# A change to a kernel

A Trainium2 kernel in raw Bass. Each change is traced through the code before it is run; then its result is given, and at the end why.

## The inputs

From the reference program:

~~~python
kernel_name = 'mk_seq_preln_d1_jaxref_r8_da3bb0'
~~~

The reference program's inputs, by name, type and shape:

~~~text
L0_attn_x: float32 [8, 512, 128]
L0_attn_Wq: float32 [128, 128]
L0_attn_bq: float32 [128]
L0_attn_Wk: float32 [128, 128]
L0_attn_bk: float32 [128]
L0_attn_Wv: float32 [128, 128]
L0_attn_bv: float32 [128]
L0_attn_Wo: float32 [128, 128]
L0_attn_bo: float32 [128]
L0_ffn_Wg_s: float32 [256, 128]
L0_ffn_Wu_s: float32 [256, 128]
L0_ffn_Wd_s: float32 [128, 256]
L0_ffn_Wg: float32 [8, 256, 128]
L0_ffn_Wu: float32 [8, 256, 128]
L0_ffn_Wd: float32 [8, 128, 256]
L0_ffn_Wr: float32 [8, 128]
L0_ffn_rb: float32 [8]
~~~

## The kernel

This version passes the check below. Parts that the changes do not touch are left out, as marked.

~~~python
from contextlib import ExitStack
import numpy as np
import concourse.bass as bass
from concourse import mybir
ALU = mybir.AluOpType
ACT = mybir.ActivationFunctionType
AX = mybir.AxisListType
F32 = mybir.dt.float32
F16 = mybir.dt.float16
U32 = mybir.dt.uint32
I32 = mybir.dt.int32
P = 128
ROWS, SEQ, DM = 8, 512, 128
HEADS, DK = 16, 8
GROUPS, PER = 4, 4
TT = SEQ // P
EXP, HID, CH = 9, 256, 2
ROUTED = EXP - 1
PAD = ROUTED + 6
EPS = 1e-5
GRID = 128.0
MAGIC_K, MAGIC_Q = 1.5 * 2.0 ** 15, 2.0 ** 15
KSCALE = 8.0
QSCALE = (GRID / KSCALE) * 30.0 / (np.sqrt(DK) * 2.0 * np.pi)
SIN_SCALE = -float(np.nextafter(np.float32(2.0 * np.pi / GRID), np.float32(0.0)))
PAIRS = HEADS // 2
SUM_ROW, BACK_ROW = 24, 25
def two_halves(hi, lo):
    bits = np.array([lo, hi], np.float16).view(np.float32)
    return float(bits[0])
TWO_MAGIC_Q = two_halves(MAGIC_Q, MAGIC_Q)
TWO_MAGIC_K = two_halves(MAGIC_K, MAGIC_K)
TWO_BACK_K = -two_halves(-MAGIC_K, -MAGIC_K)
XSCALE, WSCALE = 256.0, 64.0
HSCALE = 16.0
UNSCALE = 1.0 / (XSCALE * WSCALE)
DOWN_UNSCALE = 1.0 / (HSCALE * WSCALE)
WCOLS = 2 * HID + CH * DM
TO_WHOLE = 1.5 * 2.0 ** 23
SLOTS = 2 * GROUPS * TT
UNITS = SLOTS // 2
RING = 4
LAG = 4
LAST_SUMS = {0: 14, 2: 15}
TAIL = ROWS * SLOTS
TAIL_SUMS = {0: 14, 1: 15}
S_XT1, S_COPYX1, S_Q, S_SCALEQ, S_K, S_SCALEK, S_V = 1, 2, 3, 4, 8, 9, 11
S_QHI, S_QLO, S_KHI, S_PLACEV, S_KLO, S_KNEG = 5, 6, 10, 13, 16, 17
S_STOREQ, S_LOADQ, S_STOREK, S_LOADK = 7, 12, 18, 23
S_STATS1, S_AGGR1, S_POW1, S_APPLY1, S_ADDBO = 27, 28, 28, 29, 31
S_COPYO, S_OUT, S_RES, S_STATS2, S_AGGR2, S_POW2, S_APPLY2, S_XHI, S_XLO = 3, 6, 7, 8, 9, 9, 11, 14, 15
S_XT2, S_COPYX2, S_ROUTE, S_LOGIT, S_TANH, S_TOP, S_CHOOSE = 16, 17, 19, 20, 20, 21, 22
S_PREFIX, S_DISPATCH, S_SCATTER = 23, 24, 27
E_COPYO, E_OUT, E_RES, E_POW2, E_APPLY2, E_XS = 1, 3, 3, 4, 5, 5
E_XT2, E_COPYX2, E_ROUTE, E_LOGIT, E_TANH, E_TOP = 9, 9, 11, 11, 11, 12
E_TILES = 12
PREP_FIRST, PREP_EVERY = 12, 4
ROUTE_GROUPS = [(0, 1), (2, 3), (4, 5), (6,)]
DENSE = 7
GROUP_OF = {j: g for g, rows in enumerate(ROUTE_GROUPS) for j in rows}
GTILES = [2 * TT * len(rows) + ROUTED - 1 for rows in ROUTE_GROUPS]
MAXT = max(GTILES)
MAXN = TT * max(len(rows) for rows in ROUTE_GROUPS)
XT, HR, HB, YR = 5, 5, 6, 6
BATCH = 6
BANKS = 3
def token_tile(g, j, t):
    return MAXN - TT * len(ROUTE_GROUPS[g]) + TT * ROUTE_GROUPS[g].index(j) + t
def scatter_slot(g, k):
    return SLOTS * (ROUTE_GROUPS[g][-1] + 1) + S_SCATTER + k
SCATTERS = [2 * TT * len(rows) for rows in ROUTE_GROUPS]
SHARED, SPARSE, FULL = "shared", "sparse", "full"
def plan():
    shared = [(SLOTS * (j + 1) + S_COPYX2 + 3, (SHARED, j, t, None)) for j in range(ROWS - 1) for t in range(TT)]
    sparse = [(scatter_slot(g, SCATTERS[g]) + 6, (SPARSE, g, i, None)) for g in range(len(ROUTE_GROUPS)) for i in range(GTILES[g])]
    tiles, slots = [], []
    for a in range(SLOTS + 1, TAIL, 2):
        urgent = shared and a >= SLOTS * (shared[0][1][1] + 2) + 24
        queue = shared if urgent else sparse if sparse and sparse[0][0] <= a else shared
        if queue and queue[0][0] <= a:
            tiles.append(queue.pop(0)[1])
            slots.append(a)
    late = [tile for _, tile in shared]
    dense = [(SHARED, DENSE, t, None) for t in range(TT)] + [(FULL, DENSE, t, e) for e in range(ROUTED) for t in range(TT)]
    a = TAIL
    while sparse or late or dense:
        ready = sparse and sparse[0][0] <= a
        if late and not (ready and (a - TAIL) % 2):
            tiles.append(late.pop(0))
            slots.append(a)
        elif a >= TAIL + E_TILES and dense and not (ready and (a - TAIL) % 2):
            tiles.append(dense.pop(0))
            slots.append(a)
        elif ready:
            tiles.append(sparse.pop(0)[1])
            slots.append(a)
        a += 1
    return tiles, slots
TILES, GU_SLOT = plan()
NT = len(TILES)
def down_slots():
    out = []
    for a in GU_SLOT:
        a = a + 6 if a < TAIL - 2 else a + 4
        out.append(max(a, out[-1]) if out else a)
    return out
D_SLOT = down_slots()
HID_SLOT = [a + 1 if a < TAIL else a for a in GU_SLOT]
ROUTED_TILES = [i for i, tile in enumerate(TILES) if tile[0] == SPARSE]
RANK = {i: r for r, i in enumerate(ROUTED_TILES)}
D_MAIN = sum(a < TAIL + 2 for a in D_SLOT)
GU_MAIN = sum(a < TAIL + 2 for a in GU_SLOT)
LAST_TILE = {}
for _i, _tile in enumerate(TILES):
    LAST_TILE[_tile[:2]] = _i
END = D_SLOT[-1] + 1
def batches():
    return [(g, a, min(a + BATCH, GTILES[g])) for g in range(len(ROUTE_GROUPS)) for a in range(0, GTILES[g], BATCH)]
BATCHES = batches()
def row_slots():
    out = []
    for r, i in enumerate(ROUTED_TILES):
        g = TILES[i][1]
        a = scatter_slot(g, SCATTERS[g]) + 1
        if r >= XT:
            a = max(a, GU_SLOT[ROUTED_TILES[r - XT]] + 1)
        out.append(max(a, out[-1]) if out else a)
    return out
ROW_SLOT = row_slots()
Y_SLOT = [D_SLOT[i] + 1 for i in ROUTED_TILES]
LAST_RANK = [RANK[LAST_TILE[SPARSE, g]] for g in range(len(ROUTE_GROUPS))]
# ... lines 132 to 143 left out
GATHER_SLOT = gather_slots()
GATHERS_BEFORE = [sum(SCATTERS[:g]) for g in range(len(ROUTE_GROUPS))]
def combine_slot(g, row):
    return GATHER_SLOT[g][2 * TT * (row + 1) - 1] + 3
END = max(END, combine_slot(len(ROUTE_GROUPS) - 1, 0) + 3)
def at(slots):
    found = {}
    for i, a in enumerate(slots):
        found.setdefault(a, []).append(i)
    return found
GU_AT, D_AT, HID_AT = at(GU_SLOT), at(D_SLOT), at(HID_SLOT)
ROWS_AT, Y_AT = at(ROW_SLOT), at(Y_SLOT)
BATCH_AT = at([GU_SLOT[TILES.index((SPARSE, g, first, None))] - 1 for g, first, _ in BATCHES])
for _j in range(ROWS - 1):
    assert _j + 2 >= ROWS or GU_SLOT[LAST_TILE[SHARED, _j]] < SLOTS * (_j + 3) + S_XT2
def scatters_at(a):
    return [(g, k // (2 * TT), k // 2 % TT, k % 2) for g in range(len(ROUTE_GROUPS))
            for k in [a - scatter_slot(g, 0)] if 0 <= k < SCATTERS[g]]
def gathers_at(a):
    return [(g, k // (2 * TT), k // 2 % TT, k % 2) for g in range(len(ROUTE_GROUPS))
            for k, slot in enumerate(GATHER_SLOT[g]) if slot == a]
def combines_at(a):
    return [(g, row) for g, rows in enumerate(ROUTE_GROUPS) for row in range(len(rows)) if combine_slot(g, row) == a]
def combined_rows(g, row):
    return sum(len(rows) for rows in ROUTE_GROUPS[:g]) + row + 1
def prep_at(a):
    e, off = divmod(a - PREP_FIRST, PREP_EVERY)
    return e if 0 <= e < EXP and off == 0 else None
def sine_attention_moe_kernel(nc, x, wq, bq, wk, bk, wv, bv, wo, bo, wgu, wd, wr, rb, ident, out):
    with ExitStack() as ctx:
        def sb(name, shape, dt=F32):
            return ctx.enter_context(nc.sbuf_tensor(name, shape, dt))
        def ps(name, shape):
            return ctx.enter_context(nc.psum_tensor(name, shape, F32))
        def sem(name):
            return ctx.enter_context(nc.semaphore(name))
        def sems(name, n):
            return [sem(f"{name}{i}") for i in range(n)]
        def dram(name, shape, dt):
            return nc.dram_tensor(name, shape, dt, kind="Internal").ap()
# ... lines 184 to 209 left out
        x_pack = [sb(f"x_pack{i}", [P, TT, 2 * DM], F16) for i in range(4)]
        x2_t = [sb(f"x2_t{i}", [P, 2 * SEQ], F16) for i in range(2)]
# ... lines 212 to 223 left out
        top8, wanted = sb("top8", [P, TT, 8]), sb("wanted", [P, TT, 8])
        mask = [sb(f"mask{i}", [P, MAXN + 1, ROUTED], F16) for i in range(2)]
        weight = [sb(f"weight{i}", [P, MAXN, ROUTED]) for i in range(2)]
        place = [[sb(f"place{i}{c}", [P, MAXN], U32) for c in "ab"] for i in range(len(ROUTE_GROUPS))]
# ... lines 228 to 230 left out
        scan = [sb(f"scan{i}", [P, 2 * ROUTED]) for i in range(4)]
        before = sb("before", [P, ROUTED])
        pos, chosen = sb("pos", [P, MAXN, ROUTED]), sb("chosen", [P, MAXN, ROUTED])
        far, both = sb("far", [P, MAXN]), sb("both", [P, MAXN])
        is_far, far_w, near_w = (sb(n, [P, MAXN, ROUTED]) for n in ("is_far", "far_w", "near_w"))
        tile_no, started, passed = sb("tile_no", [P, MAXT]), sb("started", [P, MAXT, ROUTED]), sb("passed", [P, MAXT])
        lane = sb("lane", [P, P])
        q_three, k_three = (dram(n, (P, 3, SEQ), F16) for n in ("q_three", "k_three"))
        q_four, k_four = (dram(n, (P, 4, SEQ), F16) for n in ("q_four", "k_four"))
        x_sorted = [dram(f"x_sorted{i}", (MAXT * P, 2 * DM), F16) for i in range(2)]
        y_sorted = [dram(f"y_sorted{i}", (MAXT * P, DM), F32) for i in range(2)]
        ld_x0, ld_x1, ld_x, ld_id, ld_qk, ld_wv, ld_small, ld_wo, ld_r = (
            sem(n) for n in ("ld_x0", "ld_x1", "ld_x", "ld_id", "ld_qk", "ld_wv", "ld_small", "ld_wo", "ld_r"))
        zeroed, lanes, consts, table_step = sem("zeroed"), sem("lanes"), sem("consts"), sem("table_step")
        magic_step, magic_rows, bias_ready = sem("magic_step"), sem("magic_rows"), sem("bias_ready")
        staged, w_hi_ready, w_split = sems("staged", 2), sem("w_hi_ready"), sem("w_split")
        stats_done, mv_done, var_ready, rstd_ready = (
            sems(n, 2) for n in ("stats_done", "mv_done", "var_ready", "rstd_ready"))
        xn_ready, xs_ready, x_hi_ready, pack_ready = (sem(n) for n in ("xn_ready", "xs_ready", "x_hi_ready", "pack_ready"))
        res_ready = sem("res_ready")
        xt1_done, xt_ready = sem("xt1_done"), sem("xt_ready")
        q_done, k_done, v_done = sem("q_done"), sem("k_done"), sem("v_done")
        qf_ready, kf_ready, v_ready = sem("qf_ready"), sem("kf_ready"), sem("v_ready")
        q_hi_ready, k_hi_ready = sem("q_hi_ready"), sem("k_hi_ready")
        q_split, k_split, k_negated = sem("q_split"), sem("k_split"), sem("k_negated")
        q_stored, k_stored = sem("q_stored"), sem("k_stored")
        q_first, k_first, q_loaded, k_loaded = sem("q_first"), sem("k_first"), sem("q_loaded"), sem("k_loaded")
        scored, sined, summed = sem("scored"), sem("sined"), sem("summed")
        o_ready, y_done, x1_done = sem("o_ready"), sem("y_done"), sem("x1_done")
        xt2_done, x2t_ready = sem("xt2_done"), sem("x2t_ready")
        r_done, logit_ready, tanh_ready = sem("r_done"), sem("logit_ready"), sem("tanh_ready")
        top_step, mask_ready, weight_ready = sem("top_step"), sem("mask_ready"), sem("weight_ready")
        ranked, pos_ready, place_step, places_ready, experts_ready, shares_ready = (
            sem(n) for n in ("ranked", "pos_ready", "place_step", "places_ready", "experts_ready", "shares_ready"))
        cleared, scattered, gathered = sem("cleared"), sem("scattered"), sems("gathered", 2)
        xt_loaded, y_stored = sems("xt_loaded", XT), sems("y_stored", YR)
        gu_done, gate_ready, hid_ready, hid_hi_ready, hid_lo_ready, down_done, d_read = (
            sem(n) for n in ("gu_done", "gate_ready", "hid_ready", "hid_hi_ready", "hid_lo_ready", "down_done", "d_read"))
        half_summed, combined, out_stored = sem("half_summed"), sem("combined"), sem("out_stored")
        def x_row(b):
            return x_all[:, b * TT * DM:(b + 1) * TT * DM]
        def x_tile(b, t):
            return x_all[:, (b * TT + t) * DM:(b * TT + t + 1) * DM]
        block = ctx.enter_context(nc.Block())
        def gu_bank(i):
            return g_banks[i % BANKS] if i >= GU_MAIN else g_ps[:, :]
        def d_bank(i):
            return (d_banks[i % BANKS] if i >= D_MAIN else d_ps[:, :])[:, 0:DM]
        def weights_of(e, first, end):
            at = (ROUTED if e == 0 else e - 1) * 2 * WCOLS
            return w_all[:, at + first:at + end]
        def scattered_by(g):
            return 16 * (GATHERS_BEFORE[g] + SCATTERS[g])
        @block.sync
        def _(sync):
            x_tiles = x.rearrange("b (t p) d -> p b t d", p=P)
            out_rows = out.rearrange("b (t p) d -> p b t d", p=P)
            def load_x(b, loaded):
                sync.dma_start(x_row(b).rearrange("p (t d) -> p t d", t=TT), x_tiles[:, b]).then_inc(loaded, 16)
            def store_k(n):
                sync.wait_ge(k_split, n + 1)
                sync.dma_start(k_three[:, 0:2], k_parts[:, :, :]).then_inc(k_stored, 16)
                sync.dma_start(k_three[:, 2:3], k_parts[:, 0:1, :]).then_inc(k_stored, 16)
                sync.wait_ge(k_negated, n + 1)
                sync.dma_start(k_four[:, 0:2], k_minus[:, :, :]).then_inc(k_stored, 16)
                sync.dma_start(k_four[:, 2:4], k_minus[:, :, :]).then_inc(k_stored, 16)
            def store_q(n):
                sync.wait_ge(q_split, n + 1)
                if n == 1:
                    sync.wait_ge(q_first, 64)
                    sync.wait_ge(q_loaded, 64)
                hi, lo = (q_parts[:, i:i + 1, :] for i in range(2))
                sync.dma_start(q_four[:, 0:2], hi.broadcast_to([P, 2, SEQ])).then_inc(q_stored, 16)
                sync.dma_start(q_four[:, 2:4], lo.broadcast_to([P, 2, SEQ])).then_inc(q_stored, 16)
                sync.dma_start(q_three[:, 0:2], hi.broadcast_to([P, 2, SEQ])).then_inc(q_stored, 16)
                sync.dma_start(q_three[:, 2:3], lo).then_inc(q_stored, 16)
            def load_heads(tile, three, four, pairs, loaded):
                for i in range(2):
                    for row, n, store in ((0, 3, three), (32, 4, four)):
                        heads = store.rearrange("(j i d) g t -> i (d g) j t", j=PAIRS, i=2)
                        row += 64 * i
                        sync.dma_start(tile[row:row + DK * n, pairs, :], heads[i][:, pairs, :]).then_inc(loaded, 16)
            def load_queries(n):
                sync.wait_ge(q_stored, 64 * n + 64)
                load_heads(queries[n % 2], q_three, q_four, slice(0, PAIRS), q_loaded)
            def load_keys(n):
                sync.wait_ge(k_stored, 64 * n + 64)
                load_heads(keys[n % 2], k_three, k_four, slice(0, PAIRS), k_loaded)
            def stage_weights(e):
                if e >= 2:
                    sync.wait_ge(w_split, e - 1)
                mine = stage[e % 2]
                sync.dma_start(mine[:, 0:2 * HID], wgu[e]).then_inc(staged[e % 2], 16)
                sync.dma_start(mine[:, 2 * HID:].rearrange("p (c n) -> p c n", c=CH),
                               wd[e].rearrange("(c p) n -> p c n", p=P)).then_inc(staged[e % 2], 16)
            def load_rows(r):
                _, g, tile, _ = TILES[ROUTED_TILES[r]]
                sync.wait_ge(scattered, scattered_by(g))
                if r >= XT:
                    sync.wait_ge(gu_done, ROUTED_TILES[r - XT] + 1)
                sync.dma_start_transpose(xt[r % XT][:, :, :], x_sorted[g % 2][tile * P:(tile + 1) * P, :]).then_inc(xt_loaded[r % XT], 16)
            def clear(i):
                sync.wait_ge(zeroed, 1)
                sync.dma_start(x_sorted[i].rearrange("(t p) n -> p t n", p=P),
                               zeros[:, :].unsqueeze(1).broadcast_to([P, MAXT, 2 * DM])).then_inc(cleared, 16)
            def store_y(r):
                i = ROUTED_TILES[r]
                _, g, tile, _ = TILES[i]
                if tile == 0 and g >= 2:
                    for row in range(len(ROUTE_GROUPS[g - 2])):
                        sync.wait_ge(gathered[row], 16 * 2 * TT * (g - 1))
                sync.wait_ge(d_read, i + 1)
                sync.dma_start(y_sorted[g % 2][tile * P:(tile + 1) * P, :], y_sb[r % YR][:, :]).then_inc(y_stored[r % YR], 16)
            def store_row(j, count):
                sync.wait_ge(combined, count)
                sync.dma_start(out_rows[:, j], x_row(j).rearrange("p (t d) -> p t d", t=TT)).then_inc(out_stored, 16)
            def store_last(t):
                sync.wait_ge(d_read, TILES.index((FULL, DENSE, t, ROUTED - 1)) + 1)
                sync.dma_start(out_rows[:, DENSE, t], x_tile(DENSE, t)).then_inc(out_stored, 16)
            load_x(0, ld_x0)
            sync.dma_start(wv_s[:, :], wv).then_inc(ld_wv, 16)
# ... lines 352 to 364 left out
            for a in range(END + 1):
# ... lines 366 to 372 left out
                if a in (PREP_FIRST - 6, PREP_FIRST - 4):
                    stage_weights((a - PREP_FIRST + 6) // 2)
                if a in (SLOTS + 16, SLOTS + 18):
                    clear((a - SLOTS - 16) // 2)
                if b + 1 < ROWS:
                    if s == S_STOREQ:
                        store_q(b + 1)
                    if s == S_LOADQ:
                        load_queries(b + 1)
                    if s == S_STOREK:
                        store_k(b + 1)
                    if s == S_LOADK:
                        load_keys(b + 1)
                e = prep_at(a - 2)
                if e is not None and e + 2 < EXP:
                    stage_weights(e + 2)
                for g, row in combines_at(a - 2):
                    store_row(ROUTE_GROUPS[g][row], combined_rows(g, row))
                for t in range(TT):
                    if D_SLOT[TILES.index((FULL, DENSE, t, ROUTED - 1))] == a:
                        store_last(t)
            sync.wait_ge(out_stored, 16 * (ROWS - 1 + TT))
            sync.wait_ge(q_stored, 64 * ROWS)
            sync.wait_ge(k_stored, 64 * ROWS)
            for i in range(YR):
                sync.wait_ge(y_stored[i], 16 * len(range(i, len(ROUTED_TILES), YR)))
        @block.tensor
        def _(pe):
            def xt1(n):
                pe.wait_ge(xn_ready, 2 * n + 2)
                if n == 1 or n == 2:
                    pe.wait_ge(v_ready, n)
                if n >= 3:
                    pe.wait_ge(logit_ready, n - 2)
# ... lines 407 to 410 left out
            def project_q(n, bank):
                pe.wait_ge(xt_ready, n + 1)
                pe.matmul(bank, wq_s[:, :], xn_t[:, :], start=True, stop=True).then_inc(q_done, 1)
            def project_k(n, bank):
                if n:
                    pe.wait_ge(qf_ready, n + 1)
                if n >= 2:
                    pe.wait_ge(x1_done, n - 1)
                pe.matmul(bank, wk_s[:, :], xn_t[:, :], start=True, stop=True).then_inc(k_done, 1)
            def project_v(n, bank):
                if n:
                    pe.wait_ge(kf_ready, n + 1)
                for t in range(TT):
                    mm = pe.matmul(bank[:, t * P:(t + 1) * P], xn_t[:, t * P:(t + 1) * P], wv_s[:, :],
                                   start=True, stop=True)
                mm.then_inc(v_done, 1)
            def scores(b, u):
# ... lines 428 to 436 left out
                if b or u >= 2:
                    pe.wait_ge(sined, b * SLOTS + u - 1)
                elif u == 1:
                    pe.wait_ge(v_ready, 1)
                for i in range(2):
                    rows = slice(64 * i, 64 * i + 64)
# ... lines 443 to 445 left out
            def sum_values(b, k):
                j, kt = k // TT, k % TT
                pe.wait_ge(sined, b * SLOTS + 2 * k + 2)
                if k == 0:
                    pe.wait_ge(v_ready, b + 1)
                    if b:
                        pe.wait_ge(o_ready, b)
# ... lines 453 to 457 left out
            def project_out(j):
                pe.wait_ge(o_ready, j + 1)
                if j + 2 < ROWS:
                    pe.wait_ge(qf_ready, j + 3)
                else:
                    pe.wait_ge(logit_ready, j)
                    pe.wait_ge(pos_ready, sum(rows[-1] <= j - 1 for rows in ROUTE_GROUPS))
                for t in range(TT):
                    mm = pe.matmul(r_ps[:, t * P:(t + 1) * P], o_t[:, t * P:(t + 1) * P], wo_s[:, :],
                                   start=True, stop=True)
                mm.then_inc(y_done, 1)
            def xt2(j):
                pe.wait_ge(pack_ready, j + 1)
                if j + 2 < ROWS:
                    pe.wait_ge(v_ready, j + 3)
                turned_rows = r_ps[:, :].bitcast(F16)
                for half in range(2):
                    for t in range(TT):
                        mm = pe.transpose(turned_rows[:, half * SEQ + t * P:half * SEQ + (t + 1) * P],
                                          x_pack[j % 4][:, t, half * DM:(half + 1) * DM], id16[:, :])
                mm.then_inc(xt2_done, 1)
            def route(j):
                pe.wait_ge(x2t_ready, j + 1)
                x_t = x2_t[j % 2]
                for t in range(TT):
                    here = r_ps[:, t * ROUTED:(t + 1) * ROUTED]
                    hi, lo = (x_t[:, half * SEQ + t * P:half * SEQ + (t + 1) * P] for half in range(2))
                    pe.matmul(here, hi, wr_hi[:, :], start=True, stop=False)
                    pe.matmul(here, hi, wr_lo[:, :], start=False, stop=False)
                    pe.matmul(here, lo, wr_hi[:, :], start=False, stop=False)
                    mm = pe.matmul(here, lo, wr_lo[:, :], start=False, stop=True)
                mm.then_inc(r_done, 1)
            def ranks(g):
                last = ROUTE_GROUPS[g][-1]
                t0 = token_tile(g, ROUTE_GROUPS[g][0], 0)
                picked = mask[g % 2]
                pe.wait_ge(mask_ready, last + 1)
                pe.wait_ge(logit_ready, last + 1)
                pe.matmul(r_ps[:, t0 * ROUTED:(MAXN + 1) * ROUTED], upper[:, :],
                          picked[:, t0:MAXN + 1, :].rearrange("p t e -> p (t e)"), start=True, stop=False, skip_group_check=True)
# ... lines 498 to 504 left out
            def look_up(g, first, end):
                pe.wait_ge(experts_ready, g + 1)
                _, found = nc.values_load_multi_w_load_instructions(
                    expert[g][0:1, first:end], engines=[mybir.EngineType.PE], min_val=0, max_val=(ROUTED - 1) * 2 * WCOLS,
                    skip_runtime_bounds_check_because="tile_experts clamps the table")
                for k, value in enumerate(found):
                    place_of[g, first + k] = value
            def columns(i, first):
                kind, row, t, e = TILES[i]
                if kind == SPARSE:
                    return w_all[:, bass.ds(place_of[row, t] + first, P)]
                return weights_of(e + 1 if kind == FULL else 0, first, first + P)
            def gate_up(i):
                kind, row, t, e = TILES[i]
                if kind == SPARSE:
                    r = RANK[i]
                    pe.wait_ge(xt_loaded[r % XT], 16 * (r // XT + 1))
                    hi, lo = xt[r % XT][:, 0, :], xt[r % XT][:, 1, :]
                else:
                    pe.wait_ge(x2t_ready, row + 1)
                    hi, lo = (x2_t[row % 2][:, half * SEQ + t * P:half * SEQ + (t + 1) * P] for half in range(2))
                pe.wait_ge(w_split, 1 if kind == SHARED else EXP)
                if i >= GU_MAIN + BANKS - 1:
                    pe.wait_ge(hid_ready, i - BANKS + 1)
                elif i:
                    pe.wait_ge(hid_ready, min(i, GU_MAIN))
                bank = gu_bank(i)
                for c in range(2 * CH):
                    here = bank[:, c * P:(c + 1) * P]
# ... lines 534 to 536 left out
                    mm = pe.matmul(here, w_lo, hi, start=False, stop=True)
                mm.then_inc(gu_done, 1)
            def down(i):
                pe.wait_ge(hid_lo_ready, i + 1)
# ... lines 541 to 561 left out
            pe.wait_ge(ld_wo, 16)
            pe.wait_ge(consts, 3)
            for a in range(END + 1):
                b, s = divmod(a, SLOTS)
# ... lines 566 to 583 left out
                    if s == S_Q:
                        project_q(b + 1, r_ps[:, :])
                    if s == S_K:
                        project_k(b + 1, r_ps[:, :])
                    if s == S_V:
                        project_v(b + 1, r_ps[:, :])
                if 1 <= b < ROWS:
                    if s == S_OUT:
                        project_out(b - 1)
                    if s == S_XT2:
                        xt2(b - 1)
                    if s == S_ROUTE:
                        route(b - 1)
                    if s == S_PREFIX and b - 1 in GROUP_OF and ROUTE_GROUPS[GROUP_OF[b - 1]][-1] == b - 1:
                        ranks(GROUP_OF[b - 1])
                if tail == E_OUT:
                    project_out(ROWS - 1)
                if tail == E_XT2:
                    xt2(ROWS - 1)
                if tail == E_ROUTE:
                    route(ROWS - 1)
        @block.scalar
        def _(act):
            def copy_xt(n):
                act.wait_ge(xt1_done, n + 1)
                if n:
                    act.wait_ge(v_done, n)
                act.activation(xn_t[:, :], r_ps[:, :], ACT.Copy).then_inc(xt_ready, 1)
            def scale_q(n, bank):
                act.wait_ge(q_done, n + 1)
                if n:
                    act.wait_ge(q_split, n)
                act.activation(qf[:, :], bank, ACT.Identity, bias=bqs[:, 0:1], scale=float(QSCALE)).then_inc(qf_ready, 1)
            def scale_k(n, bank):
                act.wait_ge(k_done, n + 1)
                if n:
                    act.wait_ge(k_split, n)
                act.activation(kf[:, :], bank, ACT.Identity, bias=bks[:, 0:1], scale=KSCALE).then_inc(kf_ready, 1)
            def sine(b, u):
                k = u // 2
                act.wait_ge(scored, b * SLOTS + u + 1)
                if b or k >= RING:
                    act.wait_ge(summed, b * UNITS + k - RING + 1)
                act.activation(attn[k % RING][:, 2 * (u % 2):2 * (u % 2) + 2, :], score[u % 2][:, :, :], ACT.Sin,
                               scale=SIN_SCALE).then_inc(sined, 1)
            def copy_o(j):
                act.wait_ge(summed, j * UNITS + UNITS)
                if j:
                    act.wait_ge(y_done, j)
                act.activation(o_t[:, :], o_ps[:, :], ACT.Copy).then_inc(o_ready, 1)
            def copy_x2(j):
                act.wait_ge(xt2_done, j + 1)
                act.activation(x2_t[j % 2][:, :], r_ps[:, :].bitcast(F16), ACT.Copy).then_inc(x2t_ready, 1)
            def tanh_half(j):
                act.wait_ge(logit_ready, j + 1)
                act.activation(tanh_z[:, :, :], logit[:, :, :], ACT.Tanh, scale=0.5).then_inc(tanh_ready, 1)
            def silu(i):
                act.wait_ge(gu_done, i + 1)
                if i >= 2:
                    act.wait_ge(hid_ready, i - 1)
                act.activation(gate[i % 2][:, :], gu_bank(i)[:, 0:HID], ACT.Silu, scale=UNSCALE).then_inc(gate_ready, 1)
# ... lines 645 to 657 left out
            def store_first_q():
                act.wait_ge(q_split, 1)
                hi, lo = (q_parts[:, i:i + 1, :] for i in range(2))
                act.dma_start(q_four[:, 0:2], hi.broadcast_to([P, 2, SEQ])).then_inc(q_stored, 16)
                act.dma_start(q_four[:, 2:4], lo.broadcast_to([P, 2, SEQ])).then_inc(q_stored, 16)
                act.dma_start(q_three[:, 0:2], hi.broadcast_to([P, 2, SEQ])).then_inc(q_stored, 16)
                act.dma_start(q_three[:, 2:3], lo).then_inc(q_stored, 16)
            def load_first_q(pairs, loaded):
                for i in range(2):
                    for row, n, store in ((0, 3, q_three), (32, 4, q_four)):
                        heads = store.rearrange("(j i d) g t -> i (d g) j t", j=PAIRS, i=2)
                        row += 64 * i
                        act.dma_start(queries[0][row:row + DK * n, pairs, :], heads[i][:, pairs, :]).then_inc(loaded, 16)
# ... lines 671 to 675 left out
            for a in range(END + 1):
                b, s = divmod(a, SLOTS)
                tail = a - TAIL
                if b < ROWS:
# ... lines 680 to 683 left out
                    if s == S_COPYX1:
                        copy_xt(b + 1)
                    if s == S_SCALEQ:
                        scale_q(b + 1, r_ps[:, :])
                    if s == S_SCALEK:
                        scale_k(b + 1, r_ps[:, :])
                if 1 <= b < ROWS:
                    if s == S_COPYO:
                        copy_o(b - 1)
                    if s == S_COPYX2:
                        copy_x2(b - 1)
                    if s == S_TANH:
                        tanh_half(b - 1)
                if tail == E_COPYO:
                    copy_o(ROWS - 1)
                if tail == E_COPYX2:
                    copy_x2(ROWS - 1)
                if tail == E_TANH:
                    tanh_half(ROWS - 1)
        @block.vector
        def _(dve):
            def norm_stats(n, which):
                for t in range(TT):
                    ins = dve.bn_stats(stats[which][:, t, :], x_tile(n, t))
                ins.then_inc(stats_done[which], 1)
            def norm_aggr(n, which):
# ... lines 710 to 714 left out
                if which == 0:
                    dve.tensor_scalar(var_eps[0][:, :], mv[0][:, :, 1], EPS, None, ALU.add).then_inc(var_ready[0], 1)
                else:
                    dve.tensor_scalar(var_eps[1][:, :], mv[1][:, :, 1], EPS, 1.0 / XSCALE ** 2, ALU.add, ALU.mult).then_inc(var_ready[1], 1)
            def norm_first(n, tiles):
                dve.wait_ge(rstd_ready[0], n + 1)
                if n:
                    dve.wait_ge(xt1_done, n)
                for t in tiles:
                    ins = dve.tensor_scalar(xn[:, t, :], x_tile(n, t), mv[0][:, t, 0:1], rstd[0][:, t:t + 1], ALU.subtract, ALU.mult)
                ins.then_inc(xn_ready, 1)
            def norm_second(n, tiles):
                dve.wait_ge(rstd_ready[1], n + 1)
                for t in tiles:
                    ins = dve.tensor_scalar(xs[:, t, :], x_tile(n, t), mv[1][:, t, 0:1], rstd[1][:, t:t + 1], ALU.subtract, ALU.mult)
                ins.then_inc(xs_ready, 1)
            def place_v(n, bank):
                dve.wait_ge(v_done, n + 1)
                for t in range(TT):
# ... lines 734 to 737 left out
                    ins = dve.tensor_tensor(dst, src, bias, ALU.add)
                ins.then_inc(v_ready, 1)
            def q_hi(n):
                dve.wait_ge(qf_ready, n + 1)
                if n:
                    dve.wait_ge(q_stored, 64 * n)
                dve.tensor_copy(q_parts[:, 0, :], qf[:, :]).then_inc(q_hi_ready, 1)
            def q_lo(n):
                dve.wait_ge(q_hi_ready, n + 1)
                dve.tensor_tensor(q_parts[:, 1, :], qf[:, :], q_parts[:, 0, :], ALU.subtract).then_inc(q_split, 1)
            def k_hi(n):
                dve.wait_ge(kf_ready, n + 1)
                if n:
                    dve.wait_ge(k_stored, 64 * n)
                dve.tensor_copy(k_parts[:, 0, :], kf[:, :]).then_inc(k_hi_ready, 1)
            def k_lo(n):
                dve.wait_ge(k_hi_ready, n + 1)
                dve.tensor_tensor(k_parts[:, 1, :], kf[:, :], k_parts[:, 0, :], ALU.subtract).then_inc(k_split, 1)
            def k_neg(n):
                dve.wait_ge(k_split, n + 1)
                dve.tensor_scalar(k_minus[:, :, :], k_parts[:, :, :], -1.0, None, ALU.mult).then_inc(k_negated, 1)
            def magic_queries(par):
                dve.memset(queries[par][:, :, :].rearrange("p h t -> p (h t)").bitcast(F32), TWO_MAGIC_Q).then_inc(magic_rows, 1)
            def magic_keys(par):
                dve.tensor_copy(keys[par][:, :, :].rearrange("p h t -> p (h t)").bitcast(F32),
                                magic[:, 0:1].broadcast_to([P, PAIRS * SEQ // 2])).then_inc(magic_rows, 1)
            def split_weights(e):
                dve.wait_ge(w_hi_ready, e + 1)
                dve.scalar_tensor_tensor(out=weights_of(e, WCOLS, 2 * WCOLS), in0=stage[e % 2], scalar=WSCALE, in1=weights_of(e, 0, WCOLS),
                                         op0=ALU.mult, op1=ALU.subtract).then_inc(w_split, 1)
            def residual(j):
                dve.wait_ge(y_done, j + 1)
                dve.wait_ge(res_ready, j + 1)
                dve.tensor_tensor(x_row(j), r_ps[:, :], x_row(j), ALU.add).then_inc(x1_done, 1)
                dve.wait_ge(x1_done, j + 1)
            def pack_hi(j):
                dve.wait_ge(xs_ready, 2 * j + 2)
                if j >= 4:
                    dve.wait_ge(scattered, scattered_by(GROUP_OF[j - 4]))
                    dve.wait_ge(xt2_done, j - 3)
                dve.tensor_copy(x_pack[j % 4][:, :, 0:DM], xs[:, :, :]).then_inc(x_hi_ready, 1)
            def pack_lo(j):
                dve.wait_ge(x_hi_ready, j + 1)
                mine = x_pack[j % 4]
                dve.tensor_tensor(mine[:, :, DM:2 * DM], xs[:, :, :], mine[:, :, 0:DM], ALU.subtract).then_inc(pack_ready, 1)
            def logits(j):
                dve.wait_ge(r_done, j + 1)
                bias = rb_s[:, :].unsqueeze(1).broadcast_to([P, TT, ROUTED])
                dve.scalar_tensor_tensor(out=logit[:, :, :], in0=r_ps[:, 0:TT * ROUTED].rearrange("p (t e) -> p t e", t=TT),
                                         scalar=UNSCALE, in1=bias, op0=ALU.mult, op1=ALU.add).then_inc(logit_ready, 1)
# ... lines 788 to 797 left out
            def choose(j):
# ... lines 799 to 806 left out
                if j in GROUP_OF:
                    dve.tensor_scalar(mask[g % 2][:, t0:t0 + TT, :], rest[:, :, 0:ROUTED], -1.5, None, ALU.is_lt).then_inc(mask_ready, 1)
                dve.scalar_tensor_tensor(out=weight[g % 2][:, t0:t0 + TT, :], in0=rest[:, :, 0:ROUTED], scalar=-1.5,
                                         in1=prob[:, :, 0:ROUTED], op0=ALU.is_lt, op1=ALU.mult).then_inc(weight_ready, 1)
            def settle(g, k):
                dve.wait_ge(place_step, 13 * g + k)
            def parts(g):
# ... lines 814 to 817 left out
                settle(g, 1)
                dve.tensor_scalar(whole[:, :], spread[:, :], TO_WHOLE, None, ALU.add).then_inc(place_step, 1)
                settle(g, 2)
                dve.tensor_scalar(scan[0][:, ROUTED:], whole[:, :], TO_WHOLE, None, ALU.subtract).then_inc(place_step, 1)
                settle(g, 3)
                for k in range(3):
# ... lines 824 to 830 left out
            def places(g):
                tiles = slice(token_tile(g, ROUTE_GROUPS[g][0], 0), MAXN)
                dve.wait_ge(pos_ready, g + 1)
                dve.scalar_tensor_tensor(out=chosen[:, tiles, :], in0=pos[:, tiles, :], scalar=1.0, in1=mask[g % 2][:, tiles, :],
                                         op0=ALU.add, op1=ALU.mult).then_inc(place_step, 1)
                settle(g, 8)
                dve.tensor_reduce(far[:, tiles], chosen[:, tiles, :], AX.X, ALU.max)
                dve.tensor_reduce(both[:, tiles], chosen[:, tiles, :], AX.X, ALU.add).then_inc(place_step, 1)
                settle(g, 9)
                dve.scalar_tensor_tensor(out=place[g][0][:, tiles], in0=both[:, tiles], scalar=-1.0, in1=far[:, tiles],
                                         op0=ALU.add, op1=ALU.subtract)
                dve.tensor_scalar(place[g][1][:, tiles], far[:, tiles], -1.0, None, ALU.add).then_inc(places_ready, 1)
            def tile_experts(g):
                nt = GTILES[g]
                ends = scan[3][0:1, ROUTED:].unsqueeze(1).broadcast_to([1, nt, ROUTED])
                dve.tensor_tensor(started[0:1, 0:nt, :], ends, tile_no[0:1, 0:nt].unsqueeze(2).broadcast_to([1, nt, ROUTED]), ALU.is_le).then_inc(place_step, 1)
                settle(g, 10)
                dve.tensor_reduce(passed[0:1, 0:nt], started[0:1, 0:nt, :], AX.X, ALU.add).then_inc(place_step, 1)
                settle(g, 11)
                dve.tensor_scalar(expert[g][0:1, 0:nt], passed[0:1, 0:nt], float(ROUTED - 1), float(2 * WCOLS), ALU.min, ALU.mult).then_inc(experts_ready, 1)
            def shares(g):
                t0 = token_tile(g, ROUTE_GROUPS[g][0], 0)
                tiles, n = slice(t0, MAXN), MAXN - t0
                w = weight[g % 2][:, tiles, :]
                dve.tensor_tensor(is_far[:, tiles, :], chosen[:, tiles, :], far[:, tiles].unsqueeze(2).broadcast_to([P, n, ROUTED]), ALU.is_equal).then_inc(place_step, 1)
                settle(g, 12)
                dve.tensor_tensor(far_w[:, tiles, :], is_far[:, tiles, :], w, ALU.mult).then_inc(place_step, 1)
                settle(g, 13)
                dve.tensor_tensor(near_w[:, tiles, :], w, far_w[:, tiles, :], ALU.subtract).then_inc(shares_ready, 1)
                dve.tensor_reduce(share[g][1][:, tiles], far_w[:, tiles, :], AX.X, ALU.add)
                dve.wait_ge(shares_ready, 2 * g + 1)
                dve.tensor_reduce(share[g][0][:, tiles], near_w[:, tiles, :], AX.X, ALU.add).then_inc(shares_ready, 1)
# ... lines 863 to 872 left out
            def read_down(i):
# ... lines 874 to 882 left out
                if kind == FULL:
                    dve.wait_ge(weight_ready, ROWS)
                    dve.wait_ge(d_read, TILES.index((FULL, row, t, e - 1) if e else (SHARED, row, t, None)) + 1)
                    scale = weight[len(ROUTE_GROUPS) % 2][:, t, e:e + 1]
                else:
                    dve.wait_ge(x1_done, row + 1)
                    scale = DOWN_UNSCALE
                dve.scalar_tensor_tensor(out=x_tile(row, t), in0=here, scalar=scale, in1=x_tile(row, t), op0=ALU.mult, op1=ALU.add).then_inc(d_read, 1)
            def combine(g, row, c):
                j = ROUTE_GROUPS[g][row]
                if c == 0:
                    dve.wait_ge(gathered[row], 16 * 2 * TT * (g + 1))
                    dve.wait_ge(d_read, LAST_TILE[SHARED, j] + 1)
                    dve.wait_ge(shares_ready, 2 * g + 2)
                else:
                    dve.wait_ge(half_summed, combined_rows(g, row))
                for t in range(TT):
                    tile = token_tile(g, j, t)
                    ins = dve.scalar_tensor_tensor(out=x_tile(j, t), in0=y_back[:, row * 2 * TT + 2 * t + c, :], scalar=share[g][c][:, tile:tile + 1],
                                                   in1=x_tile(j, t), op0=ALU.mult, op1=ALU.add)
                ins.then_inc(combined if c else half_summed, 1)
            magic_queries(0)
            dve.wait_ge(ld_x0, 16)
# ... lines 906 to 910 left out
            dve.wait_ge(magic_step, 1)
            dve.tensor_scalar(magic_back[:, :], magic_back[:, :], TWO_BACK_K, None, ALU.mult).then_inc(magic_step, 1)
            norm_first(0, (0, 1))
            norm_first(0, (2, 3))
# ... lines 915 to 924 left out
            dve.wait_ge(ld_small, 48)
            dve.wait_ge(consts, 1)
            place_v(0, score[1][:, 0, :])
            dve.wait_ge(ld_x1, 16)
# ... lines 929 to 933 left out
            magic_keys(1)
            dve.wait_ge(consts, 3)
            for a in range(END + 1):
                b, s = divmod(a, SLOTS)
# ... lines 938 to 963 left out
                if 1 <= b < ROWS:
# ... lines 965 to 972 left out
                    if s in (S_APPLY2, S_APPLY2 + 1):
                        norm_second(j, (0, 1) if s == S_APPLY2 else (2, 3))
                    if s == S_XHI:
                        pack_hi(j)
                    if s == S_XLO:
                        pack_lo(j)
                    if s == S_LOGIT:
                        logits(j)
                    if s == S_TOP:
                        top_two(j)
                    if s == S_CHOOSE:
                        choose(j)
                    if last and s == S_DISPATCH:
                        parts(GROUP_OF[j])
                    if last and s == S_DISPATCH + 1:
                        places(GROUP_OF[j])
                    if last and s == S_DISPATCH + 2:
                        tile_experts(GROUP_OF[j])
                    if last and s == S_DISPATCH + 7:
                        shares(GROUP_OF[j])
                if tail == E_RES:
                    residual(ROWS - 1)
                    norm_stats(ROWS - 1, 1)
                    norm_aggr(ROWS - 1, 1)
                if tail == E_APPLY2:
                    norm_second(ROWS - 1, (0, 1))
                    norm_second(ROWS - 1, (2, 3))
                if tail == E_XS:
# ... lines 1001 to 1015 left out
        def _(pool):
            def inv_sqrt(n, which):
                pool.wait_ge(var_ready[which], n + 1)
                pool.tensor_tensor(rstd[which][:, :], var_eps[which][:, :], minus_half[:, :], ALU.pow).then_inc(rstd_ready[which], 1)
            def add_bo(n):
                pool.wait_ge(xn_ready, 2 * n + 2)
                row = x_row(n).rearrange("p (t d) -> p t d", t=TT)
                pool.tensor_tensor(row, row, bo_s[:, :].unsqueeze(1).broadcast_to([P, TT, DM]), ALU.add).then_inc(res_ready, 1)
            def weights_hi(e):
                pool.wait_ge(staged[e % 2], 32 * (e // 2 + 1))
                pool.tensor_scalar(weights_of(e, 0, WCOLS), stage[e % 2], WSCALE, 1.0, ALU.mult, ALU.mult).then_inc(w_hi_ready, 1)
            def hidden_lo(i):
                pool.wait_ge(hid_hi_ready, i + 1)
                pool.tensor_tensor(hid_lo[i % HB][:, :], hid[i % HR][:, :], hid_hi[i % HB][:, :], ALU.subtract).then_inc(hid_lo_ready, 1)
            def scatter(g, row, t, c):
                j = ROUTE_GROUPS[g][row]
                tile = token_tile(g, j, t)
                if (row, t, c) == (0, 0, 0):
                    pool.wait_ge(places_ready, g + 1)
                    pool.wait_ge(cleared, 32)
                pool.indirect_dma_start(out=x_sorted[g % 2], out_offset=bass.IndirectOffsetOnAxis(ap=place[g][c][:, tile:tile + 1], axis=0),
                                        in_=x_pack[j % 4][:, t, :], in_offset=None).then_inc(scattered, 16)
            def gather(g, row, t, c):
                j = ROUTE_GROUPS[g][row]
# ... lines 1040 to 1048 left out
            pool.memset(vals[0][:, :, :], 0.0)
            pool.memset(vals[1][:, :, :], 0.0).then_inc(consts, 1)
            pool.wait_ge(consts, 1)
            inv_sqrt(0, 0)
            pool.wait_ge(xn_ready, 2)
# ... lines 1054 to 1066 left out
            pool.wait_ge(ld_id, 16)
            pool.tensor_scalar(id16[:, :], id_s[:, :], 1.0, 1.0, ALU.mult, ALU.mult).then_inc(consts, 1)
            pool.wait_ge(ld_r, 16)
            pool.tensor_scalar(wr64[:, :], wr_s[:, :], WSCALE, 1.0, ALU.mult, ALU.mult).then_inc(table_step, 1)
            pool.wait_ge(table_step, 1)
            pool.tensor_scalar(wr_hi[:, :], wr64[:, :], 1.0, 1.0, ALU.mult, ALU.mult).then_inc(table_step, 1)
            pool.wait_ge(table_step, 2)
            pool.tensor_tensor(wr_lo[:, :], wr64[:, :], wr_hi[:, :], ALU.subtract).then_inc(consts, 1)
            pool.wait_ge(ld_small, 48)
            add_bo(0)
# ... lines 1077 to 1097 left out
def kernel(L0_attn_x, L0_attn_Wq, L0_attn_bq, L0_attn_Wk, L0_attn_bk, L0_attn_Wv, L0_attn_bv, L0_attn_Wo, L0_attn_bo,
# ... lines 1099 to 1117 left out
    args = [nc.dram_tensor(n, a.shape, mybir.dt.from_np(a.dtype), kind="ExternalInput").ap() for n, a in arrays.items()]
    out = nc.dram_tensor("out", (ROWS, SEQ, DM), F32, kind="ExternalOutput").ap()
# ... lines 1120 to 1122 left out
~~~

## The check

Each version is built for the chip and then run in the instruction-level simulator with its race detector on. The run must end, and the outputs must be finite and agree with the reference within bounds. A version can fail by a data race, a semaphore race, a deadlock, NaN or inf, wrong values, a read of memory that it has not written, or a refusal by the build. The simulator fills memory that was never written with NaN and refuses most reads of bytes that still belong to an earlier tile.

## Change 1, to the kernel above

~~~diff
--- before.py
+++ after.py
@@ -49,8 +49,8 @@
 S_STOREQ, S_LOADQ, S_STOREK, S_LOADK = 7, 12, 18, 23
 S_STATS1, S_AGGR1, S_POW1, S_APPLY1, S_ADDBO = 27, 28, 28, 29, 31
 S_COPYO, S_OUT, S_RES, S_STATS2, S_AGGR2, S_POW2, S_APPLY2, S_XHI, S_XLO = 3, 6, 7, 8, 9, 9, 11, 14, 15
-S_XT2, S_COPYX2, S_ROUTE, S_LOGIT, S_TANH, S_TOP, S_CHOOSE = 16, 17, 19, 20, 20, 21, 22
-S_PREFIX, S_DISPATCH, S_SCATTER = 23, 24, 27
+S_STOREX2, S_LOADX2, S_ROUTE, S_LOGIT, S_TANH, S_TOP, S_CHOOSE = 15, 17, 20, 21, 21, 22, 23
+S_PREFIX, S_DISPATCH, S_SCATTER = 24, 25, 28
 E_COPYO, E_OUT, E_RES, E_POW2, E_APPLY2, E_XS = 1, 3, 3, 4, 5, 5
 E_XT2, E_COPYX2, E_ROUTE, E_LOGIT, E_TANH, E_TOP = 9, 9, 11, 11, 11, 12
 E_TILES = 12
@@ -71,7 +71,7 @@
 SCATTERS = [2 * TT * len(rows) for rows in ROUTE_GROUPS]
 SHARED, SPARSE, FULL = "shared", "sparse", "full"
 def plan():
-    shared = [(SLOTS * (j + 1) + S_COPYX2 + 3, (SHARED, j, t, None)) for j in range(ROWS - 1) for t in range(TT)]
+    shared = [(SLOTS * (j + 1) + S_LOADX2 + 4, (SHARED, j, t, None)) for j in range(ROWS - 1) for t in range(TT)]
     sparse = [(scatter_slot(g, SCATTERS[g]) + 6, (SPARSE, g, i, None)) for g in range(len(ROUTE_GROUPS)) for i in range(GTILES[g])]
     tiles, slots = [], []
     for a in range(SLOTS + 1, TAIL, 2):
@@ -155,7 +155,7 @@
 ROWS_AT, Y_AT = at(ROW_SLOT), at(Y_SLOT)
 BATCH_AT = at([GU_SLOT[TILES.index((SPARSE, g, first, None))] - 1 for g, first, _ in BATCHES])
 for _j in range(ROWS - 1):
-    assert _j + 2 >= ROWS or GU_SLOT[LAST_TILE[SHARED, _j]] < SLOTS * (_j + 3) + S_XT2
+    assert _j + 2 >= ROWS or GU_SLOT[LAST_TILE[SHARED, _j]] < SLOTS * (_j + 3) + S_LOADX2
 def scatters_at(a):
     return [(g, k // (2 * TT), k // 2 % TT, k % 2) for g in range(len(ROUTE_GROUPS))
             for k in [a - scatter_slot(g, 0)] if 0 <= k < SCATTERS[g]]
@@ -237,6 +237,7 @@
         lane = sb("lane", [P, P])
         q_three, k_three = (dram(n, (P, 3, SEQ), F16) for n in ("q_three", "k_three"))
         q_four, k_four = (dram(n, (P, 4, SEQ), F16) for n in ("q_four", "k_four"))
+        x_rows = [dram(f"x_rows{i}", (SEQ, 2 * DM), F16) for i in range(2)]
         x_sorted = [dram(f"x_sorted{i}", (MAXT * P, 2 * DM), F16) for i in range(2)]
         y_sorted = [dram(f"y_sorted{i}", (MAXT * P, DM), F32) for i in range(2)]
         ld_x0, ld_x1, ld_x, ld_id, ld_qk, ld_wv, ld_small, ld_wo, ld_r = (
@@ -257,7 +258,7 @@
         q_first, k_first, q_loaded, k_loaded = sem("q_first"), sem("k_first"), sem("q_loaded"), sem("k_loaded")
         scored, sined, summed = sem("scored"), sem("sined"), sem("summed")
         o_ready, y_done, x1_done = sem("o_ready"), sem("y_done"), sem("x1_done")
-        xt2_done, x2t_ready = sem("xt2_done"), sem("x2t_ready")
+        rows_stored, x2t_loaded, xt2_done, x2t_ready = (sem(n) for n in ("rows_stored", "x2t_loaded", "xt2_done", "x2t_ready"))
         r_done, logit_ready, tanh_ready = sem("r_done"), sem("logit_ready"), sem("tanh_ready")
         top_step, mask_ready, weight_ready = sem("top_step"), sem("mask_ready"), sem("weight_ready")
         ranked, pos_ready, place_step, places_ready, experts_ready, shares_ready = (
@@ -279,6 +280,11 @@
         def weights_of(e, first, end):
             at = (ROUTED if e == 0 else e - 1) * 2 * WCOLS
             return w_all[:, at + first:at + end]
+        def wait_turned(engine, j):
+            if j == DENSE:
+                engine.wait_ge(x2t_ready, 1)
+            else:
+                engine.wait_ge(x2t_loaded, 16 * TT * (j + 1))
         def scattered_by(g):
             return 16 * (GATHERS_BEFORE[g] + SCATTERS[g])
         @block.sync
@@ -323,6 +329,19 @@
                 sync.dma_start(mine[:, 0:2 * HID], wgu[e]).then_inc(staged[e % 2], 16)
                 sync.dma_start(mine[:, 2 * HID:].rearrange("p (c n) -> p c n", c=CH),
                                wd[e].rearrange("(c p) n -> p c n", p=P)).then_inc(staged[e % 2], 16)
+            def store_normed(j):
+                sync.wait_ge(pack_ready, j + 1)
+                if j >= 2:
+                    sync.wait_ge(x2t_loaded, 16 * TT * (j - 1))
+                sync.dma_start(x_rows[j % 2].rearrange("(t p) n -> p t n", p=P), x_pack[j % 4][:, :, :]).then_inc(rows_stored, 16)
+            def turn_normed(j):
+                sync.wait_ge(rows_stored, 16 * (j + 1))
+                if j >= 2:
+                    sync.wait_ge(gu_done, LAST_TILE[SHARED, j - 2] + 1)
+                    sync.wait_ge(r_done, j - 1)
+                halves = x2_t[j % 2][:, :].rearrange("p (h n) -> p h n", h=2)
+                for t in range(TT):
+                    sync.dma_start_transpose(halves[:, :, t * P:(t + 1) * P], x_rows[j % 2][t * P:(t + 1) * P, :]).then_inc(x2t_loaded, 16)
             def load_rows(r):
                 _, g, tile, _ = TILES[ROUTED_TILES[r]]
                 sync.wait_ge(scattered, scattered_by(g))
@@ -386,12 +405,18 @@
                 e = prep_at(a - 2)
                 if e is not None and e + 2 < EXP:
                     stage_weights(e + 2)
+                if 1 <= b < ROWS:
+                    if s == S_STOREX2:
+                        store_normed(b - 1)
+                    if s == S_LOADX2:
+                        turn_normed(b - 1)
                 for g, row in combines_at(a - 2):
                     store_row(ROUTE_GROUPS[g][row], combined_rows(g, row))
                 for t in range(TT):
                     if D_SLOT[TILES.index((FULL, DENSE, t, ROUTED - 1))] == a:
                         store_last(t)
             sync.wait_ge(out_stored, 16 * (ROWS - 1 + TT))
+            sync.wait_ge(rows_stored, 16 * DENSE)
             sync.wait_ge(q_stored, 64 * ROWS)
             sync.wait_ge(k_stored, 64 * ROWS)
             for i in range(YR):
@@ -468,8 +493,6 @@
                 mm.then_inc(y_done, 1)
             def xt2(j):
                 pe.wait_ge(pack_ready, j + 1)
-                if j + 2 < ROWS:
-                    pe.wait_ge(v_ready, j + 3)
                 turned_rows = r_ps[:, :].bitcast(F16)
                 for half in range(2):
                     for t in range(TT):
@@ -477,7 +500,12 @@
                                           x_pack[j % 4][:, t, half * DM:(half + 1) * DM], id16[:, :])
                 mm.then_inc(xt2_done, 1)
             def route(j):
-                pe.wait_ge(x2t_ready, j + 1)
+                wait_turned(pe, j)
+                if j + 2 < ROWS:
+                    pe.wait_ge(v_ready, j + 3)
+                pe.wait_ge(x1_done, j + 1)
+                if j == 0:
+                    pe.wait_ge(consts, 3)
                 x_t = x2_t[j % 2]
                 for t in range(TT):
                     here = r_ps[:, t * ROUTED:(t + 1) * ROUTED]
@@ -521,7 +549,7 @@
                     pe.wait_ge(xt_loaded[r % XT], 16 * (r // XT + 1))
                     hi, lo = xt[r % XT][:, 0, :], xt[r % XT][:, 1, :]
                 else:
-                    pe.wait_ge(x2t_ready, row + 1)
+                    wait_turned(pe, row)
                     hi, lo = (x2_t[row % 2][:, half * SEQ + t * P:half * SEQ + (t + 1) * P] for half in range(2))
                 pe.wait_ge(w_split, 1 if kind == SHARED else EXP)
                 if i >= GU_MAIN + BANKS - 1:
@@ -590,8 +618,6 @@
                 if 1 <= b < ROWS:
                     if s == S_OUT:
                         project_out(b - 1)
-                    if s == S_XT2:
-                        xt2(b - 1)
                     if s == S_ROUTE:
                         route(b - 1)
                     if s == S_PREFIX and b - 1 in GROUP_OF and ROUTE_GROUPS[GROUP_OF[b - 1]][-1] == b - 1:
@@ -632,7 +658,7 @@
                     act.wait_ge(y_done, j)
                 act.activation(o_t[:, :], o_ps[:, :], ACT.Copy).then_inc(o_ready, 1)
             def copy_x2(j):
-                act.wait_ge(xt2_done, j + 1)
+                act.wait_ge(xt2_done, 1)
                 act.activation(x2_t[j % 2][:, :], r_ps[:, :].bitcast(F16), ACT.Copy).then_inc(x2t_ready, 1)
             def tanh_half(j):
                 act.wait_ge(logit_ready, j + 1)
@@ -690,8 +716,6 @@
                 if 1 <= b < ROWS:
                     if s == S_COPYO:
                         copy_o(b - 1)
-                    if s == S_COPYX2:
-                        copy_x2(b - 1)
                     if s == S_TANH:
                         tanh_half(b - 1)
                 if tail == E_COPYO:
@@ -774,7 +798,7 @@
                 dve.wait_ge(xs_ready, 2 * j + 2)
                 if j >= 4:
                     dve.wait_ge(scattered, scattered_by(GROUP_OF[j - 4]))
-                    dve.wait_ge(xt2_done, j - 3)
+                    dve.wait_ge(rows_stored, 16 * (j - 3))
                 dve.tensor_copy(x_pack[j % 4][:, :, 0:DM], xs[:, :, :]).then_inc(x_hi_ready, 1)
             def pack_lo(j):
                 dve.wait_ge(x_hi_ready, j + 1)
~~~

### Trace

1. The diff, hunk by hunk.
 - Slot constants: `S_XT2`/`S_COPYX2` (16, 17) become `S_STOREX2`/`S_LOADX2` (15, 17). ROUTE, LOGIT, TANH, TOP, CHOOSE, PREFIX, DISPATCH and SCATTER each move up by 1.
 - `plan()`: shared tiles become ready at `S_LOADX2 + 4`. The assert now uses `S_LOADX2`.
 - New DRAM `x_rows[2]`; new semaphores `rows_stored`, `x2t_loaded`; new `wait_turned`.
 - sync: new `store_normed`, `turn_normed`, their calls, and a final wait on `rows_stored`.
 - PE: `xt2` loses its `v_ready` wait and its in-loop call; `route` gains `v_ready`, `x1_done`, `consts`; `gate_up` uses `wait_turned`.
 - ACT: `copy_x2` waits `xt2_done` 1 and loses its in-loop call.
 - DVE: `pack_hi` waits `rows_stored` instead of `xt2_done`.

2. The plan and the assert. SLOTS = 2*4*4 = 32. Shared row j was ready at 32(j+1)+20 and is now ready at 32(j+1)+21. The loop visits only odd `a`, so both give +21. Sparse readiness moves from an odd slot to an even one, that is two slots later in the main loop. Can a shared row then be pushed past the assert? `urgent` forces row j from 32(j+2)+24, so its four tiles fall at the latest at +25, +27, +29, +31 of that block, below 32(j+3)+17. The assert holds.

3. `store_normed(j)`. It reads `x_pack[j % 4]` after `pack_ready` j+1. For j=0 the target `x_rows[0]` is fresh. For j=2 it waits `x2t_loaded` 64, which is all four transposes of row 0. For j=6 it waits 320, rows 0 to 4. The shapes are [128, 4, 256] on both sides. Reuse of `x_pack`: `pack_hi(4)` waits `rows_stored` 16 and `pack_hi(7)` waits 64, which cover rows 0 and 3. The final wait 16*7 = 112 matches seven calls, b = 1..7. Closed.

4. `turn_normed(j)`. It waits `rows_stored` 16(j+1), so the DRAM bytes have landed. The destination is `halves[:, :, t*P:(t+1)*P]`, [128, 2, 128] in fp16, at 256-byte offsets; the source is [128, 256]. `load_rows` issues a transpose of that same source shape. The Trainium skill's DMA page warns that transposes from two streams in flight corrupt each other; both users here issue from `sync`, which is one stream. Reuse of `x2_t[j % 2]`: `gu_done` past `LAST_TILE[SHARED, j-2]` and `r_done` j-1 cover both PE readers of row j-2.

5. Can increments of `x2t_loaded` from rows j and j+1 mix? Row j+1's transposes need `rows_stored` for j+1, hence `pack_ready` j+2. On DVE, `pack_lo(j+1)` stands a block after `logits(j)`, which waits `r_done` j+1, and `route(j)` waits `x2t_loaded` 64(j+1). Row j is therefore fully counted before row j+1 is issued. No mixing.

6. `r_ps` without the in-loop `xt2`. `route(j)` now writes it after `place_v(j+2)` (`v_ready` j+3) and `residual(j)` (`x1_done` j+1). For j=6 there is no projection, and `x1_done` 7 covers the residual read. For j=7, `xt2(7)` waits `pack_ready`, and `copy_x2(7)` gives the only `x2t_ready` increment among the printed calls, so `wait_turned` with 1 matches. Row 5's gate_ups, at slot 255 or earlier, precede `xt2(7)` at slot 265 on PE, so the ACT overwrite of `x2_t[1]` is ordered.

7. The shifted constants, against the loop `b, s = divmod(a, SLOTS)`, where s runs 0..31. ROUTE 20, LOGIT 21, TANH 21, TOP 22, CHOOSE 23 and PREFIX 24 are in range. For the dispatch family:
 - `s == S_DISPATCH`: 25, `parts`.
 - `s == S_DISPATCH + 1`: 26, `places`.
 - `s == S_DISPATCH + 2`: 27, `tile_experts`.
 - `s == S_DISPATCH + 7`: formerly 24+7 = 31, now 25+7 = 32, `shares`.
 Can s be 32? No: a remainder by 32 ends at 31. The line `if last and s == S_DISPATCH + 7: shares(GROUP_OF[j])` can never be true, and the diff leaves that line alone. `scatter_slot` is different: it is an absolute slot and may cross a block, so 28 is harmless there.

8. Does anything wait for what `shares` gives? Its increments are two to `place_step` and two to `shares_ready`; no other printed line increments `shares_ready`. `settle(g, k)` waits `place_step` at `13 * g + k`. Within group 0 the waits printed outside `shares` reach at most 11, in `tile_experts`, whose last instruction increments `experts_ready` instead. The 12th and 13th increments are the two in `shares`: one before `settle(g, 12)`, one before `settle(g, 13)`. Without them group 0 ends at 11.

9. Group 1 is rows (2, 3), with last row j=3 in block b=4. At slot 32*4+25 = 153 `parts(1)` runs. `settle(1, 1)` needs 14. The count is 11 plus the one increment due before that wait, so 12. DVE stops there unless an earlier wait stops it. Part of `parts` is left out; the numbering of the settles fixes the count, since the passing version meets 13 per group with two of them from `shares`.

10. Independently, `combine(g, row, 0)` holds `dve.wait_ge(shares_ready, 2 * g + 2)`. For g=0 that is 2, while the count stays 0. Even if the left-out lines changed the `place_step` count, this wait would hold DVE for ever. Could an unseen line call `shares`? The only printed call is the dead one, and the tail handles row 7, which belongs to no group.

11. What follows from a stopped DVE: `combined` never rises, so `store_row` on `sync` never proceeds, and `out_stored` cannot reach 16*(7+4) = 176. The run cannot end.

12. Weighing. The new DRAM path, its counts, its buffer reuse and the `r_ps` ordering all close on printed waits. The one fault is the slot shift that pushes `shares` to s = 32, outside the block. It is met on every schedule, first at `parts(1)` or at the first `combine`. No wrong value can be reported first, because the final waits are never met. The forecast is a hang of the vector queue.

Verdict before the run: it deadlocks (chance of passing: 3 in 100).

### Result

The version deadlocked.

~~~text
DeadlockException: Deadlock detected!
simulate(): machine quiescent with 50 timeline(s) still parked — deadlock:
  core 0 I-12725: parked on SemWait { wait: SyncWait { sync_type: semaphore, id: 152, ant_name: Some("scored"), wait_mode: sem_ge_imm, wait_value: Some(157), wait_reg: None }, receive_overhead_ns: 4 }
  core 0 I-14105: parked on SemWait { wait: SyncWait { sync_type: semaphore, id: 170, ant_name: Some("place_step"), wait_mode: sem_ge_imm, wait_value: Some(14), wait_reg: None }, receive_overhead_ns: 7 }
  core 0 I-15842: parked on SemWait { wait: SyncWait { sync_type: semaphore, id: 192, ant_name: Some("hid_hi_ready"), wait_mode: sem_ge_imm, wait_value: Some(28), wait_reg: None }, receive_overhead_ns: 35 }
[cut]
~~~

## Trying a fix

Steps 7 to 9 found it. The cut message parks one wait on `place_step` at 14, the `settle(1, 1)` value. `S_DISPATCH + 7` is now 32, so `shares` never runs. A repair can make it run after `tile_experts`, inside the block; slot 31 does.

~~~diff
--- before.py
+++ after.py
@@ -1013,5 +1013,5 @@
                     if last and s == S_DISPATCH + 2:
                         tile_experts(GROUP_OF[j])
-                    if last and s == S_DISPATCH + 7:
+                    if last and s == S_DISPATCH + 6:
                         shares(GROUP_OF[j])
                 if tail == E_RES:
~~~

`shares` returns to s = 31, its slot before the change, four slots after `tile_experts` at 27. Each group then again gives 13 increments of `place_step` and two of `shares_ready`, so `settle(1, 1)` and `combine` can pass. The risk is a second fault behind the first in the new DRAM path or in the later sparse tiles, which the run had not reached. The printed waits there close, so a pass is likely. Chance of passing: 85 in 100.

The patched version passed the check.

The run confirms that the call at slot 31 ends the stall, and that the `x_rows` path and the shifted slots pass with it; the patched version was not run on a chip. The patch cures the fault, adds no wait and keeps all of change 1, the later dispatch slots included. It gives up only the one-slot shift of `shares`, which returns to its old slot.

## Why change 1 failed

The rule comes from the code: a semaphore wait whose increments were never emitted is never met. Before the change `S_DISPATCH + 7` was 24 + 7 = 31, the last value that a remainder by `SLOTS` can take, so the test had no slot to spare. A chip would hang too, since the missing instructions are missing from the program itself; not run there.

The trace in hindsight. Steps 7 to 9 decided it, and they hold. Step 12 left open whether `parts(1)` or the first `combine` stops the queue; the message settles it as `parts(1)`. Step 9 rested on left-out lines of `parts`, and step 10 on `shares` having no unseen call; the result bears both out. The closures of the new `x_rows` path in steps 3 to 6 are supported, in the simulator, by the patched version's pass.

To carry over. When a schedule constant is shifted, recompute every `s == CONST + n` test against the largest value `s` can take. One that leaves the range drops its instructions without an error, so then count which waits relied on their increments.
